# A change to a kernel

A Trainium2 kernel in raw Bass. Each change is traced through the code before it is run; then its result is given, and at the end why.

## The inputs

The reference program's inputs, by name, type and shape:

~~~text
x: float32 [96, 1024]
src: int32 [1632]
dst: int32 [1632]
edge_type_5: int32 [1632]
L0_gnn_edge_type_weights: float32 [4]
L0_gnn_wq: float32 [1024, 1024]
L0_gnn_bq: float32 [1024]
L0_gnn_wk: float32 [1024, 1024]
L0_gnn_bk: float32 [1024]
L0_gnn_wv: float32 [1024, 1024]
L0_gnn_bv: float32 [1024]
L0_gnn_wiq: float32 [1024, 1024]
L0_gnn_biq: float32 [1024]
L0_gnn_wik: float32 [1024, 1024]
L0_gnn_bik: float32 [1024]
L0_gnn_wiv: float32 [1024, 1024]
L0_gnn_biv: float32 [1024]
L0_gnn_wo: float32 [1024, 1024]
L0_gnn_bo: float32 [1024]
L1_gnn_W_self0: float32 [1024, 1024]
L1_gnn_W_neigh0: float32 [1024, 1024]
L1_gnn_b0: float32 [1024]
L1_gnn_W_self1: float32 [1024, 1024]
L1_gnn_W_neigh1: float32 [1024, 1024]
L1_gnn_b1: float32 [1024]
L2_gnn_W: float32 [1024, 1024]
L2_gnn_b: float32 [1024]
L3_gnn_W1: float32 [1024, 256]
L3_gnn_b1: float32 [256]
L3_gnn_W2: float32 [256, 1024]
L3_gnn_b2: float32 [1024]
~~~

## The kernel

This version passes the check below. Parts that the changes do not touch are left out, as marked.

~~~python
import concourse.bass as bass
from concourse import mybir
from contextlib import ExitStack
N, D, F = 96, 1024, 256
P = 128
KC = D // P
H, DH = 16, 64
NE, EC = 1632, 17
# ... lines 9 to 14 stand in the diff
TRI = 32768.0
UNITS, UNIT = 50, 2 * D
RAW, RING = 5, 10
DIRECT_UNITS = (20, 21, 22)
Q, K, V, Q2, K2, V2, O, SAGE0, SAGE1, GCN2, GCN3A, GCN3B = range(12)
# ... lines 20 to 28 stand in the diff
    count, out = [0] * 8, {}
    for t, (name, halves) in enumerate(EVENTS):
        for j in range(halves):
            b = 4 + 2 * (t % 2) + j
            count[b] += 1
            out[name, j] = (b, count[b])
    return out
FILL = bank_fills()
# ... lines 37 to 42 stand in the diff
for _name in ACT_HI:
    for _j in range(1 if _name == "gT" else 2):
        HI_COUNT[_name, _j] = len(HI_COUNT) + 1
def gnn_kernel(nc, x_in, weights, biases, edges, edge_w, out):
    f32, f32r, bf16, i32 = mybir.dt.float32, mybir.dt.float32r, mybir.dt.bfloat16, mybir.dt.int32
    ALU, ACT, AX = mybir.AluOpType, mybir.ActivationFunctionType, mybir.AxisListType
    ctx = ExitStack()
    with ctx:
        def sb(name, shape, dt=f32):
            return ctx.enter_context(nc.sbuf_tensor(name, shape, dt))
        def sem(name):
            return ctx.enter_context(nc.semaphore(name))
        raw = sb("raw", [P, RAW, 2, D])
        w_hi = sb("w_hi", [P, RING, D], f32r)
# ... lines 57 to 59 left out
        ev = sb("ev", [N, 2, D])
        a_hi = sb("a_hi", [P, 3, KC, N], f32r)
        a_lo = sb("a_lo", [P, 3, KC, N], f32r)
        vT = sb("vT", [P, KC, N])
        q2T = sb("q2T", [P, KC, N])
        k2T = sb("k2T", [P, KC, N])
        S = sb("S", [N, EC, N])
        PT = sb("PT", [N, EC, N])
        onehot = PT[:, :, :].rearrange("p c n -> p (c n)").bitcast(bf16).rearrange("p (k c n) -> p k c n", k=2, c=EC)
# ... lines 69 to 85 stand in the diff
        bcol = sb("bcol", [N, 12])
        edges_i = sb("edges_i", [N, 3, EC], i32)
        edges_f = sb("edges_f", [N, 3, EC])
        src, dst, typ = (edges_f[:, n, :] for n in range(3))
# ... lines 90 to 96 stand in the diff
        mterm = sb("mterm", [N, 3, N])
        mask = sb("mask", [N, N])
        ew = sb("ew", [N, 4])
        ews = sb("ews", [N, 4, 4])
        C = sb("C", [N, 2, N])
# ... lines 102 to 111 left out
        nmax = sb("nmax", [N, 2, H])
        rsum = sb("rsum", [N, 2, H])
        psum = [ctx.enter_context(nc.psum_tensor(f"bank{b}", [P, HB], f32)) for b in range(8)]
        x_loaded = [sem(f"x_loaded{j}") for j in range(2)]
        edges_loaded, biases_loaded, ew_loaded = sem("edges_loaded"), sem("biases_loaded"), sem("ew_loaded")
        raw_loaded = [sem(f"raw_loaded{r}") for r in range(RAW)]
        raw_used = [sem(f"raw_used{r}") for r in range(RAW)]
        hi_ready = sem("hi_ready")
        ring_free = sem("ring_free")
        full = [sem(f"full{b}") for b in range(8)]
        drained = [sem(f"drained{b}") for b in range(8)]
# ... lines 123 to 130 stand in the diff
        max_ready, exp_ready, probs_ready = sem("max_ready"), sem("exp_ready"), sem("probs_ready")
        pool_step, dve_step, act_step = sem("pool_step"), sem("dve_step"), sem("act_step")
        out_ready, stored = sem("out_ready"), sem("stored")
        def tcols(j):
            return slice(j * HC, (j + 1) * HC)
        def hcols(j):
            return slice(j * HB, (j + 1) * HB)
        def tview(b, rows=P, k=HC):
            return psum[b][0:rows, 0:k * N].rearrange("p (c n) -> p c n", n=N)
        block = ctx.enter_context(nc.Block())
        @block.sync
        def _(sp):
            for j in range(2):
                sp.dma_start(x[:, hcols(j)], x_in[:, hcols(j)]).then_inc(x_loaded[j], 16)
            def load(u, r):
                sp.dma_start(raw[:, r, :, :].rearrange("p c n -> p (c n)"), weights[u]).then_inc(raw_loaded[r], 16)
# ... lines 147 to 157 left out
        def _(pool):
            steps = [0]
            def step(ins):
                steps[0] += 1
                ins.then_inc(pool_step, 1)
                pool.wait_ge(pool_step, steps[0])
            g = nc.gpsimd
            step(g.memset(ident[:, :], 0.0))
# ... lines 166 to 182 stand in the diff
            step(g.tensor_copy(key[:, :], key_i[:, :]))
            pool.wait_ge(edges_loaded, 16)
            step(g.tensor_copy(edges_f[:, :, :], edges_i[:, :, :]))
            step(g.tensor_scalar(pair[:, :], src, float(N), 0.0, ALU.mult, ALU.add))
# ... lines 187 to 205 stand in the diff
            w = ews[:, 3, :]
            step(g.tensor_scalar(none, kind[:, :], 0.0, None, ALU.is_equal))
            step(g.tensor_tensor(on, none, ident[:, :], ALU.mult))
            step(g.tensor_tensor(off, none, on, ALU.subtract))
            step(g.tensor_scalar(off, off, NO_EDGE, 0.0, ALU.mult, ALU.add))
            step(g.tensor_scalar(on, on, w[:, 3:4], 0.0, ALU.mult, ALU.add))
            step(g.tensor_tensor(mask[:, :], off, on, ALU.add))
            for k, m in ((1, 3), (2, 0), (3, 1), (4, 2), (5, 3)):
                step(g.tensor_scalar(on, kind[:, :], float(k), w[:, m:m + 1], ALU.is_equal, ALU.mult))
# ... lines 215 to 220 left out
            g.tensor_tensor(A1T[:, :], C[:, 0, :], mdeg[:, 1, :], ALU.mult).then_inc(A1_ready, 1)
            pool.wait_ge(dis_ready, 1)
            for k, (cc, AT) in enumerate(((1, A2T), (0, A3T))):
                by = 1 - k
                step(g.tensor_tensor(atmp[:, 2 * k, :], C[:, cc, :], ident[:, :], ALU.add))
                step(g.tensor_tensor(atmp[:, 2 * k + 1, :], atmp[:, 2 * k, :], dis[:, 1, by * N:(by + 1) * N], ALU.mult))
                g.tensor_scalar(AT[:, :], atmp[:, 2 * k + 1, :], dis[:, 1, 2 * N + by:2 * N + by + 1], 0.0,
                                ALU.mult, ALU.add).then_inc(A23_ready, 1)
# ... lines 229 to 235 stand in the diff
                act.wait_ge(act_step, steps[0])
            def weights_hi(upto):
# ... lines 238 to 244 stand in the diff
                    a.activation(w_hi[:, s % RING, :], raw[:, u % RAW, c, :], ACT.Copy).then_inc(hi_ready, 1)
                    done[0] += 1
            def wait_full(key):
# ... lines 248 to 256 stand in the diff
                    a.activation(a_hi[:, slot, j * HC:j * HC + k, :], tview(b, k=k), ACT.Copy).then_inc(act_hi, 1)
            def transposed_out(name, j, tile):
                b = wait_full((name, j))
                a.activation(tile[:, tcols(j), :], tview(b), ACT.Copy).then_inc(drained[b], 1)
            def norm(layer):
                act.wait_ge(var_ready, layer + 1)
                a.activation(lnc[:, 0:1], mv[:, 1:2], ACT.Sqrt).then_inc(std_ready, 1)
                act.wait_ge(coef_ready, layer + 1)
                for j in range(2):
# ... lines 266 to 339 stand in the diff
            v = nc.vector
            steps, done = [0], [0]
            def step(ins):
                steps[0] += 1
                ins.then_inc(dve_step, 1)
                dve.wait_ge(dve_step, steps[0])
            def weights_lo(upto):
                while done[0] < min(upto, len(SPLIT)):
                    s = done[0]
                    u, c = divmod(SPLIT[s], 2)
                    dve.wait_ge(hi_ready, s + 1)
                    v.tensor_tensor(w_lo[:, s % RING, :], raw[:, u % RAW, c, :], w_hi[:, s % RING, :].bitcast(f32),
                                    ALU.subtract).then_inc(raw_used[u % RAW], 1)
                    done[0] += 1
            def wait_full(key):
                b, n = FILL[key]
                dve.wait_ge(full[b], n)
                return b
            def copy_out(i, j):
                b = wait_full((i, j))
                v.tensor_copy(ev[:, i % 2, hcols(j)], psum[b][0:N, :]).then_inc(drained[b], 1)
            def acts_lo(name, slot, halves=2, k=HC):
                for j in range(halves):
                    b, _ = FILL[name, j]
                    dve.wait_ge(act_hi, HI_COUNT[name, j])
                    v.tensor_tensor(a_lo[:, slot, j * HC:j * HC + k, :], tview(b, k=k),
                                    a_hi[:, slot, j * HC:j * HC + k, :].bitcast(f32), ALU.subtract)\
                        .then_inc(drained[b], 1)
            def transposed_out(name, j, tile):
                b = wait_full((name, j))
                v.tensor_copy(tile[:, tcols(j), :], tview(b)).then_inc(drained[b], 1)
            def residual(i):
                for j in range(2):
                    b = wait_full((i, j))
                    v.tensor_tensor(x[:, hcols(j)], psum[b][0:N, :], x[:, hcols(j)], ALU.add).then_inc(drained[b], 1)
                    dve.wait_ge(drained[b], FILL[i, j][1])
# ... lines 376 to 378 left out
                    else:
                        ins.then_inc(dve_step, 1)
                        steps[0] += 1
            def norm(layer):
                step(v.bn_aggr(mv[:, :], stats[:, :, :].rearrange("p a b -> p (a b)")))
                v.tensor_scalar(mv[:, 1:2], mv[:, 1:2], LN_EPS, None, ALU.add).then_inc(var_ready, 1)
                dve.wait_ge(std_ready, layer + 1)
# ... lines 386 to 467 stand in the diff
                b = wait_full((name, p % 2))
                heads = slice(4 * p, 4 * p + 4)
                v.scalar_tensor_tensor(S[:, heads, :], tview(b, N), SCALE,
                                       mask[:, :].unsqueeze(1).to_broadcast([N, 4, N]), ALU.mult, ALU.add)\
                    .then_inc(drained[b], 1)
                dve.wait_ge(drained[b], FILL[name, p % 2][1])
# ... lines 474 to 518 stand in the diff
            for j in range(2):
                b = wait_full((GCN3B, j))
                v.tensor_tensor(x[:, hcols(j)], psum[b][0:N, :], x[:, hcols(j)], ALU.add).then_inc(out_ready, 1)
        @block.tensor
        def _(pe):
            t = nc.tensor
            owed = [False]
            def refill(key):
                b, n = FILL[key]
                if n > 1:
                    pe.wait_ge(drained[b], n - 1)
                return b
            def wait_drained(key):
                b, n = FILL[key]
                pe.wait_ge(drained[b], n)
            def bias(i):
# ... lines 535 to 550 stand in the diff
                        wait_drained((ready, k // HC))
                    g = 2 * (FIRST_UNIT[i] + first) + k
                    u = g // 2
                    final = last and k == KC - 1
                    if u in DIRECT_UNITS:
                        pe.wait_ge(raw_loaded[u % RAW], 16 * (u // RAW + 1))
                        for j in range(2):
                            ins = t.matmul(psum[FILL[i, j][0]][0:N, :], vT[:, k, :], raw[:, u % RAW, g % 2, hcols(j)],
                                           start=False, stop=False)
                        ins.then_inc(raw_used[u % RAW], 1)
                        continue
                    s = PLACE[g]
                    r = s % RING
                    wait_split(g)
                    hi, lo = a_hi[:, slot, k, :], a_lo[:, slot, k, :]
                    order = ([(j, n) for j in range(2) for n in range(3)] if final else
                             [(0, 0), (1, 0), (0, 1), (1, 1), (0, 2), (1, 2)])
                    for j, n in order:
                        lhs, rhs = ((hi, w_hi), (hi, w_lo), (lo, w_hi))[n]
                        b = FILL[i, j][0]
                        ins = t.matmul(psum[b][0:N, :], lhs, rhs[:, r, hcols(j)], start=False, stop=final and n == 2)
                        if final and n == 2:
                            ins.then_inc(full[b], 1)
                    if final:
                        owed[0] = True
                    else:
                        ins.then_inc(ring_free, 1)
# ... lines 578 to 580 left out
            def transpose(name, tile, j):
# ... lines 582 to 585 left out
                ins.then_inc(full[b], 1)
            def aggregate(name, tile, AT, halves=2, k=HC):
                for j in range(halves):
# ... lines 589 to 593 left out
                    ins.then_inc(full[b], 1)
            def transpose_result(name, i):
                for j in range(2):
                    wait_drained((i, j))
                    transpose(name, ev[:, i % 2, :], j)
            def compare_pairs(name, p):
                c0, c1 = PIECES[p]
                b = refill((name, p % 2))
                o = psum[b][0:N, 0:(c1 - c0) * N]
                t.matmul(o, ones[:, :], diag[:, c0:c1, :].rearrange("p c n -> p (c n)"), start=True, stop=False)
                t.matmul(o.rearrange("p (c n) -> p c n", n=N), ident_b[:, :],
                         tri_b[:, :].unsqueeze(1).to_broadcast([N, c1 - c0, N]), start=False, stop=True)\
                    .then_inc(full[b], 1)
            def pair_keys(name, p):
                c0, c1 = PIECES[p]
                b = refill((name, p % 2))
                for c in range(c0, c1):
# ... lines 611 to 669 stand in the diff
            product(V2, 0, "vT", begin=1, end=2, last=False)
            for e in range(2):
                wait_drained(("q2T", e))
                wait_drained(("k2T", e))
                for j in range(2):
                    b = refill((f"scores{e}", j))
                    for c in range(HC):
                        rows, kk = slice(DH * j, DH * j + DH), HC * e + c
                        ins = t.matmul(psum[b][0:N, c * N:(c + 1) * N], q2T[rows, kk, :], k2T[rows, kk, :],
                                       start=True, stop=True)
                    ins.then_inc(full[b], 1)
            product(V2, 0, "vT", begin=2)
            bias(O)
            for p in range(4):
# ... lines 684 to 688 left out
                ins.then_inc(full[b], 1)
            for e in range(2):
                wait_drained((V2, e))
                for j in range(2):
                    wait_drained((f"probsT{e}", j))
                b = refill(("headsT", e))
                for c in range(HC):
                    for j in range(2):
                        head = 2 * (HC * e + c) + j
                        ins = t.matmul(psum[b][DH * j:DH * j + DH, c * N:(c + 1) * N],
                                       ev[:, V2 % 2, head * DH:(head + 1) * DH], PT[:, 8 * e + 4 * j + c, :],
                                       start=True, stop=True)
# ... lines 701 to 706 stand in the diff
            pe.wait_ge(A1_ready, 1)
            aggregate("mean1T", h, A1T)
            product(SAGE0, 2, "h1T", last=False, end=4)
            pe.wait_ge(A23_ready, 1)
            b = refill(("rowsum", 0))
            t.matmul(psum[b][0:12, 0:N], bcol[:, :], A2T[:, :], start=True, stop=True).then_inc(full[b], 1)
# ... lines 713 to 727 stand in the diff
            b = FILL[GCN3A, 0][0]
            for k in range(KC):
                g = 2 * FIRST_UNIT[GCN3A] + k // 4
                if k % 4 == 0:
                    wait_drained(("h3T", k // HC))
                    wait_split(g)
                r, c = PLACE[g] % RING, slice((k % 4) * F, (k % 4 + 1) * F)
                for n, (lhs, rhs) in enumerate(((a_hi, w_hi), (a_hi, w_lo), (a_lo, w_hi))):
                    ins = t.matmul(psum[b][0:N, 0:F], lhs[:, 1, k, :], rhs[:, r, c], start=False,
                                   stop=(k == KC - 1 and n == 2))
            ins.then_inc(full[b], 1)
            bias(GCN3B)
            wait_drained((GCN3A, 0))
# ... lines 741 to 744 left out
            for j in range(2):
# ... lines 746 to 751 left out
                ins.then_inc(full[b], 1)
# ... lines 753 to 758 left out
def kernel(**inputs):
# ... lines 760 to 763 left out
    for name, transposed in WEIGHTS:
        w = np.asarray(inputs[name])
        w = w.T if transposed else w
        rows, cols = w.shape
# ... lines 768 to 770 left out
    biases = np.zeros((12, D), np.float32)
# ... lines 772 to 786 left out
~~~

## The check

Each version is built for the chip and then run in the instruction-level simulator with its race detector on. The run must end, and the outputs must be finite and agree with the reference within bounds. A version can fail by a data race, a semaphore race, a deadlock, NaN or inf, wrong values, a read of memory that it has not written, or a refusal by the build. The simulator fills memory that was never written with NaN and refuses most reads of bytes that still belong to an earlier tile.

## Change 1, to the kernel above

~~~diff
--- before.py
+++ after.py
@@ -9,6 +9,7 @@
 HB = D // 2
 HC = KC // 2
 TW = HC * N
+SR, BR = 44, 76
 LN_EPS = 1e-5
 SCALE = 1.0 / DH ** 0.5
 NO_EDGE = -1.0e30
@@ -20,9 +21,10 @@
 FIRST_UNIT = {Q: 0, K: 4, V: 8, Q2: 12, K2: 16, V2: 20, O: 24, SAGE0: 28, SAGE1: 36, GCN2: 44, GCN3A: 48, GCN3B: 49}
 SPLIT = [g for g in range(2 * UNITS) if g // 2 not in DIRECT_UNITS]
 PLACE = {g: s for s, g in enumerate(SPLIT)}
+BY_DVE = 1
 BEFORE = {i: sum(g < 2 * u for g in SPLIT) for i, u in FIRST_UNIT.items()}
-EVENTS = [("h0T", 2), ("qT", 2), ("eqA", 2), ("eqB", 2), ("kT", 2), ("keyA", 2), ("keyB", 2), ("vT", 2), ("counts", 1),
-          ("degrees", 1), ("q2T", 2), ("k2T", 2), ("scores0", 2), ("scores1", 2), ("probsT0", 2), ("probsT1", 2),
+EVENTS = [("h0T", 2), ("eqA", 2), ("eqB", 2), ("qT", 2), ("voids", 1), ("kT", 2), ("keyA", 2), ("keyB", 2),
+          ("counts", 1), ("vT", 2), ("degrees", 1), ("q2T", 2), ("k2T", 2), ("scores0", 2), ("scores1", 2), ("probsT0", 2), ("probsT1", 2),
           ("headsT", 2), ("h1T", 2), ("mean1T", 2), ("rowsum", 1), ("hiddenT", 2), ("mean2T", 2), ("h2T", 2),
           ("h3T", 2), ("gT", 1)]
 def bank_fills():
@@ -37,6 +39,7 @@
 for _i in range(12):
     for _j in range(2):
         FILL[_i, _j] = (2 * (_i % 2) + _j, _i // 2 + 1)
+WARM = {"h0T": 18, "h1T": 14, "hiddenT": 2, "h2T": 14, "h3T": 14}
 PIECES = [(0, 5), (5, 9), (9, 13), (13, 17)]
 ACT_HI = ["h0T", "qT", "kT", "vT", "headsT", "h1T", "mean1T", "hiddenT", "mean2T", "h2T", "h3T", "gT"]
 HI_COUNT = {}
@@ -69,17 +72,17 @@
         oh_src, oh_dst = onehot[:, 0], onehot[:, 1]
         diag = S
         oh_key = sb("oh_key", [N, EC, N], bf16)
-        same = sb("same", [N, 5, N], bf16)
-        b_hi = sb("b_hi", [12, D], f32r)
-        b_lo = sb("b_lo", [12, D], f32r)
-        b_raw = ev[0:12, 1, :]
-        sel = sb("sel", [12, 12, N], f32r)
-        sel_f = S[0:12, 0:12, :]
-        rs_hi = sb("rs_hi", [12, N], f32r)
-        rs_lo = sb("rs_lo", [12, N], f32r)
+        same = oh_key
+        b_parts = sb("b_parts", [BR, D], f32r)
+        b_raw = ev[0:BR, 1, :]
+        sel = sb("sel", [SR, 12, N], f32r)
+        sel_f = S[0:SR, 0:12, :]
+        rs = sb("rs", [BR, N], f32r)
+        warm = sb("warm", [P, HB], bf16)
         ident = sb("ident", [N, N])
         ident_b = sb("ident_b", [N, N], bf16)
         ones = sb("ones", [N, N])
+        ones_b = sb("ones_b", [N, 1], bf16)
         tri_b = sb("tri_b", [N, N], bf16)
         iota_i = sb("iota_i", [N, N], i32)
         iota_f = sb("iota_f", [N, N])
@@ -90,7 +93,7 @@
         pair = sb("pair", [N, EC])
         key_i = sb("key_i", [N, EC], i32)
         key = sb("key", [N, EC])
-        dup = sb("dup", [N, EC])
+        live = sb("live", [N, EC])
         kmax = sb("kmax", [N, 4, N])
         kind_i = sb("kind_i", [N, 2, N], i32)
         kind = sb("kind", [N, N])
@@ -123,8 +126,10 @@
         act_hi = sem("act_hi")
         normed = sem("normed")
         var_ready, std_ready, coef_ready = sem("var_ready"), sem("std_ready"), sem("coef_ready")
-        bias_hi, bias_lo, sel_ready, ident_ready = sem("bias_hi"), sem("bias_lo"), sem("sel_ready"), sem("ident_ready")
-        diag_ready, dup_ready, onehots_ready, keys_ready = sem("diag_ready"), sem("dup_ready"), sem("onehots_ready"), sem("keys_ready")
+        cleared, bias_hi, bias_lo = sem("cleared"), sem("bias_hi"), sem("bias_lo")
+        warm_ready, sel_f_ready, sel_ready, ident_ready = sem("warm_ready"), sem("sel_f_ready"), sem("sel_ready"), sem("ident_ready")
+        diag_ready, tri_ready, live_ready = sem("diag_ready"), sem("tri_ready"), sem("live_ready")
+        onehots_ready, keys_ready = sem("onehots_ready"), sem("keys_ready")
         kind_ready, ew_ready, mask_ready = sem("kind_ready"), sem("ew_ready"), sem("mask_ready")
         mdeg_ready, sdeg_ready, dis_ready = sem("mdeg_ready"), sem("sdeg_ready"), sem("dis_ready")
         A1_ready, A23_ready = sem("A1_ready"), sem("A23_ready")
@@ -166,17 +171,18 @@
             g.affine_select(out=ident[:, :], in_=ident[:, :], compare_op=ALU.not_equal, fill=1.0, base=0,
                             pattern=[[-1, N]], channel_multiplier=1).then_inc(ident_ready, 1)
             step(g.memset(sel_f, 0.0))
-            step(g.affine_select(out=sel_f, in_=sel_f, compare_op=ALU.not_equal, fill=1.0, base=0,
-                                 pattern=[[1, 12], [0, N]], channel_multiplier=-1))
-            g.tensor_copy(sel[:, :, :], sel_f).then_inc(sel_ready, 1)
-            pool.wait_ge(ident_ready, 1)
-            step(g.tensor_copy(ident_b[:, :], ident[:, :]))
-            step(g.memset(ones[:, :], 1.0))
-            step(g.affine_select(out=tri_b[:, :], in_=ones[:, :], compare_op=ALU.is_ge, fill=0.0, base=0,
-                                 pattern=[[-1, N]], channel_multiplier=1))
-            step(g.tensor_scalar(tri_b[:, :], tri_b[:, :], TRI, 1.0, ALU.mult, ALU.mult))
-            step(g.memset(bcol[:, :], 0.0))
-            step(g.memset(bcol[:, GCN2:GCN2 + 1], 1.0))
+            for base in (0, 32):
+                ins = g.affine_select(out=sel_f, in_=sel_f, compare_op=ALU.not_equal, fill=1.0, base=base,
+                                      pattern=[[1, 12], [0, N]], channel_multiplier=-1)
+                if base == 0:
+                    step(ins)
+                else:
+                    ins.then_inc(sel_f_ready, 1)
+            pool.wait_ge(bias_hi, 1)
+            pool.wait_ge(sel_f_ready, 1)
+            g.tensor_tensor(b_parts[32:SR, :], b_raw[32:SR, :], b_parts[32:SR, :].bitcast(f32), ALU.subtract)\
+                .then_inc(bias_lo, 1)
+            pool.wait_ge(bias_lo, 1)
             step(g.iota(iota_i[:, :], [[1, N]], base=0, channel_multiplier=0))
             step(g.tensor_copy(iota_f[:, :], iota_i[:, :]))
             step(g.iota(key_i[:, :], [[8, EC]], base=1, channel_multiplier=0))
@@ -187,19 +193,26 @@
             step(g.tensor_tensor(pair[:, :], pair[:, :], dst, ALU.add))
             step(g.tensor_tensor(key[:, :], key[:, :], typ, ALU.add))
             pool.wait_ge(sel_ready, 1)
+            pool.wait_ge(ident_ready, 1)
             g.tensor_tensor(diag[:, :, :], ident[:, :].unsqueeze(1).to_broadcast([N, EC, N]),
                             pair[:, :].unsqueeze(2).to_broadcast([N, EC, N]), ALU.mult).then_inc(diag_ready, 1)
+            step(g.tensor_copy(ident_b[:, :], ident[:, :]))
+            step(g.memset(ones[:, :], 1.0))
+            step(g.tensor_copy(ones_b[:, :], ones[:, 0:1]))
+            step(g.affine_select(out=tri_b[:, :], in_=ones[:, :], compare_op=ALU.is_ge, fill=0.0, base=0,
+                                 pattern=[[1, N]], channel_multiplier=-1))
+            g.tensor_scalar(tri_b[:, :], tri_b[:, :], TRI, 1.0, ALU.mult, ALU.mult).then_inc(tri_ready, 1)
+            step(g.memset(bcol[:, :], 0.0))
+            step(g.memset(bcol[:, GCN2:GCN2 + 1], 1.0))
             for c in range(EC):
                 g.tensor_scalar(oh_src[:, c, :], iota_f[:, :], src[:, c:c + 1], None, ALU.is_equal)\
                     .then_inc(onehots_ready, 1)
                 g.tensor_scalar(oh_dst[:, c, :], iota_f[:, :], dst[:, c:c + 1], None, ALU.is_equal)\
                     .then_inc(onehots_ready, 1)
-            pool.wait_ge(dup_ready, 4)
-            step(g.tensor_scalar(dup[:, :], dup[:, :], -1.0, 1.0, ALU.mult, ALU.add))
-            step(g.tensor_tensor(key[:, :], key[:, :], dup[:, :], ALU.mult))
-            for c in range(EC):
-                g.tensor_scalar(oh_key[:, c, :], iota_f[:, :], dst[:, c:c + 1], key[:, c:c + 1], ALU.is_equal, ALU.mult)\
-                    .then_inc(keys_ready, 1)
+            pool.wait_ge(onehots_ready, 2 * EC)
+            pool.wait_ge(live_ready, 1)
+            g.tensor_tensor(oh_key[:, :, :], oh_dst, live[:, :].unsqueeze(2).to_broadcast([N, EC, N]), ALU.mult)\
+                .then_inc(keys_ready, 1)
             pool.wait_ge(kind_ready, 1)
             pool.wait_ge(ew_ready, 1)
             none, off, on = (mterm[:, n, :] for n in range(3))
@@ -229,7 +242,7 @@
         @block.scalar
         def _(act):
             a = nc.scalar
-            steps, done = [0], [0]
+            steps, done = [0], [BY_DVE]
             def step(ins):
                 steps[0] += 1
                 ins.then_inc(act_step, 1)
@@ -238,7 +251,7 @@
                 while done[0] < min(upto, len(SPLIT)):
                     s = done[0]
                     u, c = divmod(SPLIT[s], 2)
-                    if c == 0 or s == 0:
+                    if c == 0 or s == BY_DVE:
                         act.wait_ge(raw_loaded[u % RAW], 16 * (u // RAW + 1))
                     if s >= RING:
                         act.wait_ge(ring_free, s - RING + 1)
@@ -248,9 +261,11 @@
                 b, n = FILL[key]
                 act.wait_ge(full[b], n)
                 return b
-            def copy_out(i, j, func=ACT.Copy, cols=HB):
-                b = wait_full((i, j))
-                a.activation(ev[:, i % 2, j * HB:j * HB + cols], psum[b][0:N, 0:cols], func).then_inc(drained[b], 1)
+            def copy_out(i, halves=(0, 1), func=ACT.Copy, cols=HB):
+                for j in halves:
+                    b = wait_full((i, j))
+                    a.activation(ev[:, i % 2, j * HB:j * HB + cols], psum[b][0:N, 0:cols], func)\
+                        .then_inc(drained[b], 1)
             def acts_hi(name, slot, halves=2, k=HC):
                 for j in range(halves):
                     b = wait_full((name, j))
@@ -266,74 +281,78 @@
                     a.activation(h[:, hcols(j)], x[:, hcols(j)], ACT.Relu, bias=lnc[:, 2:3], scale=lnc[:, 1:2])\
                         .then_inc(normed, 1)
             act.dma_start(edges_i[:, :, :], edges).then_inc(edges_loaded, 16)
-            act.dma_start(b_raw, biases).then_inc(biases_loaded, 16)
             act.dma_start(ew[:, :], edge_w.to_broadcast([N, 4])).then_inc(ew_loaded, 16)
+            act.wait_ge(cleared, 1)
+            for p in (0, 32, 64):
+                act.dma_start(b_raw[p:p + 12, :], biases).then_inc(biases_loaded, 16)
+            act.wait_ge(biases_loaded, 48)
+            a.activation(b_parts[:, :], b_raw, ACT.Copy).then_inc(bias_hi, 1)
+            act.wait_ge(sel_f_ready, 1)
+            a.activation(sel[:, :, :], sel_f, ACT.Copy).then_inc(sel_ready, 1)
             norm(0)
-            act.wait_ge(biases_loaded, 16)
-            a.activation(b_hi[:, :], b_raw, ACT.Copy).then_inc(bias_hi, 1)
             acts_hi("h0T", 0)
             weights_hi(BEFORE[K] + 2)
-            copy_out(Q, 0)
-            weights_hi(BEFORE[K] + 4)
+            copy_out(Q)
+            weights_hi(BEFORE[V])
             acts_hi("qT", 1)
             weights_hi(BEFORE[V] + 2)
-            copy_out(K, 0)
-            weights_hi(BEFORE[V] + 4)
+            copy_out(K)
+            weights_hi(BEFORE[Q2])
             acts_hi("kT", 2)
-            weights_hi(BEFORE[Q2] + 1)
-            copy_out(V, 0)
-            weights_hi(BEFORE[Q2] + 3)
+            weights_hi(BEFORE[Q2] + 2)
+            copy_out(V)
+            act.wait_ge(ew_loaded, 16)
+            step(a.activation(ews[:, 0, :], ew[:, :], ACT.Abs))
+            step(a.activation(ews[:, 1, :], ews[:, 0, :], ACT.Exp, scale=-1.0))
+            step(a.activation(ews[:, 2, :], ews[:, 1, :], ACT.Ln, bias=1.0))
+            weights_hi(BEFORE[K2])
             b = wait_full(("vT", 0))
             a.activation(vT[:, 0:4, :], tview(b), ACT.Copy).then_inc(drained[b], 1)
             b = wait_full(("vT", 1))
             step(a.activation(vT[:, 4:6, :], tview(b)[:, 0:2, :], ACT.Copy))
             a.activation(a_hi[:, 0, 6:8, :], tview(b)[:, 2:4, :], ACT.Copy).then_inc(act_hi, 2)
-            act.wait_ge(ew_loaded, 16)
-            step(a.activation(ews[:, 0, :], ew[:, :], ACT.Abs))
-            step(a.activation(ews[:, 1, :], ews[:, 0, :], ACT.Exp, scale=-1.0))
-            step(a.activation(ews[:, 2, :], ews[:, 1, :], ACT.Ln, bias=1.0))
-            weights_hi(BEFORE[K2] + 1)
-            copy_out(Q2, 0)
-            weights_hi(BEFORE[K2] + 4)
+            weights_hi(BEFORE[K2] + 2)
+            copy_out(Q2)
+            weights_hi(BEFORE[V2])
             transposed_out("q2T", 0, q2T)
-            weights_hi(BEFORE[V2])
-            copy_out(K2, 0)
+            transposed_out("q2T", 1, q2T)
+            weights_hi(BEFORE[V2] + 1)
+            copy_out(K2)
             transposed_out("k2T", 0, k2T)
-            weights_hi(BEFORE[V2] + 1)
+            weights_hi(BEFORE[V2] + 2)
             for p in range(4):
                 act.wait_ge(max_ready, p + 1)
                 for hh in range(4 * p, 4 * p + 4):
-                    ins = a.activation(S[:, hh, :], S[:, hh, :], ACT.Exp, bias=nmax[:, 1, hh:hh + 1],
-                                       accum_out=rsum[:, 0, hh:hh + 1])
-                    ins.then_inc(exp_ready, 1)
-            weights_hi(BEFORE[O])
-            copy_out(V2, 0)
+                    a.activation(S[:, hh, :], S[:, hh, :], ACT.Exp, bias=nmax[:, 1, hh:hh + 1],
+                                 accum_out=rsum[:, 0, hh:hh + 1]).then_inc(exp_ready, 1)
+                weights_hi(BEFORE[O] + p)
+            copy_out(V2, (0,))
             for p in (0, 2):
                 b = wait_full((f"probsT{p // 2}", p % 2))
                 a.activation(PT[:, 4 * p:4 * p + 4, :], tview(b, N), ACT.Copy).then_inc(drained[b], 1)
             acts_hi("headsT", 1)
-            weights_hi(BEFORE[SAGE0])
+            weights_hi(BEFORE[SAGE0] + 3)
             norm(1)
-            weights_hi(BEFORE[SAGE0] + 1)
+            weights_hi(BEFORE[SAGE0] + 4)
             acts_hi("h1T", 2)
             acts_hi("mean1T", 0)
             b, n = FILL["degrees", 0]
             act.wait_ge(drained[b], n)
             a.activation(dis[:, 0, :], deg[:, :], ACT.Sqrt).then_inc(sdeg_ready, 1)
-            weights_hi(BEFORE[SAGE1])
-            copy_out(SAGE0, 0, ACT.Relu)
-            weights_hi(BEFORE[SAGE1] + 1)
+            weights_hi(BEFORE[SAGE1] + 3)
+            copy_out(SAGE0, (0,), ACT.Relu)
+            weights_hi(BEFORE[SAGE1] + 3)
             acts_hi("hiddenT", 1)
             acts_hi("mean2T", 2)
-            weights_hi(BEFORE[GCN2])
+            weights_hi(BEFORE[GCN2] + 3)
             norm(2)
-            weights_hi(BEFORE[GCN2] + 1)
+            weights_hi(BEFORE[GCN2] + 4)
             acts_hi("h2T", 0)
-            weights_hi(BEFORE[GCN3A])
+            weights_hi(BEFORE[GCN3A] + 3)
             norm(3)
             acts_hi("h3T", 1)
             weights_hi(len(SPLIT))
-            copy_out(GCN3A, 0, ACT.Relu, F)
+            copy_out(GCN3A, (0,), ACT.Relu, F)
             acts_hi("gT", 2, 1, 2)
         @block.vector
         def _(dve):
@@ -386,82 +405,77 @@
                 step(v.reciprocal(lnc[:, 1:2], lnc[:, 0:1]))
                 v.scalar_tensor_tensor(lnc[:, 2:3], mv[:, 0:1], -1.0, lnc[:, 1:2], ALU.mult, ALU.mult)\
                     .then_inc(coef_ready, 1)
+            v.memset(warm[:, :], 0.0).then_inc(warm_ready, 1)
+            v.memset(b_raw, 0.0).then_inc(cleared, 1)
+            v.memset(rs[:, :].bitcast(f32), 0.0).then_inc(cleared, 1)
             for j in range(2):
                 dve.wait_ge(x_loaded[j], 16)
                 step(v.bn_stats(stats[:, j, :], x[:, hcols(j)]))
             norm(0)
-            dve.wait_ge(bias_hi, 1)
-            v.tensor_tensor(b_lo[:, :], b_raw, b_hi[:, :].bitcast(f32), ALU.subtract).then_inc(bias_lo, 1)
+            dve.wait_ge(raw_loaded[0], 16)
+            for s in range(BY_DVE):
+                v.tensor_copy(w_hi[:, s, :], raw[:, 0, s, :]).then_inc(hi_ready, 1)
+            weights_lo(BY_DVE)
             acts_lo("h0T", 0)
-            weights_lo(BEFORE[K] + 2)
-            dve.wait_ge(bias_lo, 1)
-            copy_out(Q, 1)
             weights_lo(BEFORE[K] + 4)
-            acts_lo("qT", 1)
-            def mark_voids(p):
+            def mark_same(name, p):
                 c0, c1 = PIECES[p]
-                b = wait_full((("eqA", "eqB")[p // 2], p % 2))
-                v.tensor_tensor(same[:, 0:c1 - c0, :], tview(b, N, c1 - c0),
+                b = wait_full((name, p % 2))
+                v.tensor_tensor(same[:, c0:c1, :], tview(b, N, c1 - c0),
                                 pair[:, c0:c1].unsqueeze(2).to_broadcast([N, c1 - c0, N]), ALU.is_equal)\
                     .then_inc(drained[b], 1)
-                dve.wait_ge(drained[b], FILL[(("eqA", "eqB")[p // 2], p % 2)][1])
-                v.reduce_max(dup[:, c0:c1], same[:, 0:c1 - c0, :], AX.X).then_inc(dup_ready, 1)
-                dve.wait_ge(dup_ready, p + 1)
-            weights_lo(BEFORE[K] + 5)
             dve.wait_ge(diag_ready, 1)
-            mark_voids(0)
-            mark_voids(1)
-            weights_lo(BEFORE[K] + 7)
-            mark_voids(2)
-            mark_voids(3)
-            weights_lo(BEFORE[V] + 2)
-            copy_out(K, 1)
-            weights_lo(BEFORE[V] + 4)
+            mark_same("eqA", 0)
+            mark_same("eqA", 1)
+            weights_lo(BEFORE[K] + 6)
+            mark_same("eqB", 2)
+            mark_same("eqB", 3)
+            weights_lo(BEFORE[V])
+            acts_lo("qT", 1)
+            weights_lo(BEFORE[V] + 3)
+            b = wait_full(("voids", 0))
+            v.tensor_scalar(live[:, :], psum[b][0:N, 0:EC], 0.0, None, ALU.is_equal).then_inc(drained[b], 1)
+            dve.wait_ge(drained[b], FILL["voids", 0][1])
+            v.tensor_tensor(live[:, :], live[:, :], key[:, :], ALU.mult).then_inc(live_ready, 1)
+            weights_lo(BEFORE[Q2])
             acts_lo("kT", 2)
-            def last_keys(p):
+            def last_keys(name, p):
                 c0, c1 = PIECES[p]
-                b = wait_full((("keyA", "keyB")[p // 2], p % 2))
+                b = wait_full((name, p % 2))
                 v.tensor_reduce(out=kmax[:, p, :], in_=tview(b, N, c1 - c0).rearrange("p c d -> p d c"), axis=AX.X,
                                 op=ALU.max).then_inc(drained[b], 1)
-            weights_lo(BEFORE[V] + 6)
-            last_keys(0)
-            last_keys(1)
-            weights_lo(BEFORE[V] + 7)
-            last_keys(2)
-            last_keys(3)
+            weights_lo(BEFORE[Q2] + 4)
+            last_keys("keyA", 0)
+            last_keys("keyA", 1)
+            weights_lo(BEFORE[Q2] + 5)
+            last_keys("keyB", 2)
+            last_keys("keyB", 3)
             for p in range(4):
                 b, n = FILL[("keyA", "keyB")[p // 2], p % 2]
                 dve.wait_ge(drained[b], n)
-            weights_lo(BEFORE[Q2] + 1)
-            copy_out(V, 1)
             step(v.tensor_tensor(kmax[:, 0:2, :], kmax[:, 0:2, :], kmax[:, 2:4, :], ALU.max))
             step(v.tensor_tensor(kmax[:, 0, :], kmax[:, 0, :], kmax[:, 1, :], ALU.max))
             step(v.tensor_copy(kind_i[:, 0, :], kmax[:, 0, :]))
             step(v.tensor_scalar(kind_i[:, 1, :], kind_i[:, 0, :], 7, None, ALU.bitwise_and))
             v.tensor_copy(kind[:, :], kind_i[:, 1, :]).then_inc(kind_ready, 1)
-            weights_lo(BEFORE[Q2] + 3)
+            dve.wait_ge(act_step, 3)
+            v.scalar_tensor_tensor(ews[:, 3, :], ew[:, :], 0.0, ews[:, 2, :], ALU.max, ALU.add).then_inc(ew_ready, 1)
+            weights_lo(BEFORE[Q2] + 7)
+            b = wait_full(("counts", 0))
+            v.tensor_copy(C[:, :, :], tview(b, N, 2)).then_inc(drained[b], 1)
+            weights_lo(BEFORE[K2])
             b, _ = FILL["vT", 1]
             dve.wait_ge(act_hi, HI_COUNT["vT", 1])
             v.tensor_tensor(a_lo[:, 0, 6:8, :], tview(b)[:, 2:4, :], a_hi[:, 0, 6:8, :].bitcast(f32), ALU.subtract)\
                 .then_inc(drained[b], 1)
-            dve.wait_ge(act_step, 4)
-            v.scalar_tensor_tensor(ews[:, 3, :], ew[:, :], 0.0, ews[:, 2, :], ALU.max, ALU.add).then_inc(ew_ready, 1)
-            weights_lo(BEFORE[Q2] + 6)
-            b = wait_full(("counts", 0))
-            v.tensor_copy(C[:, :, :], tview(b, N, 2)).then_inc(drained[b], 1)
-            weights_lo(BEFORE[K2] + 1)
-            copy_out(Q2, 1)
-            weights_lo(BEFORE[K2] + 2)
+            weights_lo(BEFORE[K2] + 4)
             b = wait_full(("degrees", 0))
             step(v.tensor_scalar(mdeg[:, 0, :], psum[b][0:N, 0:N], 1.0, None, ALU.max))
             v.reciprocal(mdeg[:, 1, :], mdeg[:, 0, :]).then_inc(mdeg_ready, 1)
             v.tensor_scalar(deg[:, :], psum[b][0:N, 0:2 * N + 2], 1.0, None, ALU.add).then_inc(drained[b], 1)
-            weights_lo(BEFORE[K2] + 4)
-            transposed_out("q2T", 1, q2T)
-            weights_lo(BEFORE[V2])
-            copy_out(K2, 1)
+            weights_lo(BEFORE[V2] + 1)
             transposed_out("k2T", 1, k2T)
-            weights_lo(BEFORE[V2] + 1)
+            weights_lo(BEFORE[V2] + 2)
             dve.wait_ge(mask_ready, 1)
             for p in range(4):
                 name = f"scores{p // 2}"
@@ -474,45 +488,48 @@
                 step(v.reduce_max(nmax[:, 0, heads], S[:, heads, :], AX.X))
                 v.tensor_scalar(nmax[:, 1, heads], nmax[:, 0, heads], -1.0, None, ALU.mult).then_inc(max_ready, 1)
             for p in range(4):
+                weights_lo(BEFORE[O] + p)
                 heads = slice(4 * p, 4 * p + 4)
                 dve.wait_ge(exp_ready, 4 * p + 4)
                 step(v.reciprocal(rsum[:, 1, heads], rsum[:, 0, heads]))
                 v.tensor_tensor(S[:, heads, :], S[:, heads, :],
                                 rsum[:, 1, heads].unsqueeze(2).to_broadcast([N, 4, N]), ALU.mult)\
                     .then_inc(probs_ready, 1)
-            weights_lo(BEFORE[O])
+            weights_lo(BEFORE[O] + 3)
             copy_out(V2, 1)
             for p in (1, 3):
                 b = wait_full((f"probsT{p // 2}", p % 2))
                 v.tensor_copy(PT[:, 4 * p:4 * p + 4, :], tview(b, N)).then_inc(drained[b], 1)
             acts_lo("headsT", 1)
-            weights_lo(BEFORE[SAGE0])
+            weights_lo(BEFORE[SAGE0] + 2)
             residual(O)
             norm(1)
-            weights_lo(BEFORE[SAGE0] + 1)
+            weights_lo(BEFORE[SAGE0] + 4)
             acts_lo("h1T", 2)
             acts_lo("mean1T", 0)
             dve.wait_ge(sdeg_ready, 1)
             v.reciprocal(dis[:, 1, :], dis[:, 0, :]).then_inc(dis_ready, 1)
-            weights_lo(BEFORE[SAGE0] + 6)
+            weights_lo(BEFORE[SAGE0] + 8)
             b = wait_full(("rowsum", 0))
-            step(v.tensor_copy(rs_hi[:, :], psum[b][0:12, 0:N]))
-            v.tensor_tensor(rs_lo[:, :], psum[b][0:12, 0:N], rs_hi[:, :].bitcast(f32), ALU.subtract)\
+            for p in (0, 32):
+                step(v.tensor_copy(rs[p:p + 12, :], psum[b][0:12, 0:N]))
+            v.tensor_tensor(rs[64:76, :], psum[b][0:12, 0:N], rs[0:12, :].bitcast(f32), ALU.subtract)\
                 .then_inc(drained[b], 1)
-            weights_lo(BEFORE[SAGE1])
+            weights_lo(BEFORE[SAGE1] + 2)
             b = wait_full((SAGE0, 1))
             v.tensor_scalar(ev[:, SAGE0 % 2, hcols(1)], psum[b][0:N, :], 0.0, None, ALU.max).then_inc(drained[b], 1)
-            weights_lo(BEFORE[SAGE1] + 1)
+            weights_lo(BEFORE[SAGE1] + 3)
             acts_lo("hiddenT", 1)
             acts_lo("mean2T", 2)
-            weights_lo(BEFORE[GCN2])
+            weights_lo(BEFORE[GCN2] + 2)
             residual(SAGE1)
             norm(2)
-            weights_lo(BEFORE[GCN2] + 1)
+            weights_lo(BEFORE[GCN2] + 4)
             acts_lo("h2T", 0)
-            weights_lo(BEFORE[GCN3A])
+            weights_lo(BEFORE[GCN3A] + 2)
             residual(GCN2)
             norm(3)
+            weights_lo(BEFORE[GCN3A] + 3)
             acts_lo("h3T", 1)
             weights_lo(len(SPLIT))
             acts_lo("gT", 2, 1, 2)
@@ -535,16 +552,21 @@
                 halves, cols = (1, F) if i == GCN3A else (2, HB)
                 for j in range(halves):
                     b = refill((i, j))
-                    terms = [(sel[:, i, :], b_hi), (sel[:, i, :], b_lo)]
                     if i == GCN2:
                         if j == 0:
                             wait_drained(("rowsum", 0))
-                        terms = [(rs_hi[:, :], b_hi), (rs_hi[:, :], b_lo), (rs_lo[:, :], b_hi)]
-                    for n, (lhs, rhs) in enumerate(terms):
-                        ins = t.matmul(psum[b][0:N, 0:cols], lhs, rhs[:, j * HB:j * HB + cols], start=(n == 0), stop=False)
-                        if owed[0]:
-                            ins.then_inc(ring_free, 1)
-                            owed[0] = False
+                        lhs, rows = rs[:, :], BR
+                    else:
+                        lhs, rows = sel[:, i, :], SR
+                    ins = t.matmul(psum[b][0:N, 0:cols], lhs, b_parts[0:rows, j * HB:j * HB + cols], start=True,
+                                   stop=False)
+                    if owed[0]:
+                        ins.then_inc(ring_free, 1)
+                        owed[0] = False
+            def keep_warm(name, count):
+                b = refill((name, 0))
+                for _ in range(count):
+                    t.matmul(psum[b][0:N, :], warm[:, 0:N], warm[:, :], start=True, stop=True)
             def product(i, slot, ready, first=0, last=True, begin=0, end=KC):
                 for k in range(begin, end):
                     if k % HC == 0:
@@ -611,59 +633,69 @@
                     ins = t.matmul(psum[b][0:N, (c - c0) * N:(c - c0 + 1) * N], oh_src[:, c, :], oh_key[:, c, :],
                                    start=True, stop=True)
                 ins.then_inc(full[b], 1)
+            pe.wait_ge(warm_ready, 1)
+            keep_warm("h0T", WARM["h0T"])
+            pe.wait_ge(sel_ready, 1)
+            pe.wait_ge(bias_lo, 1)
+            bias(Q)
             pe.wait_ge(ident_ready, 1)
             for j in range(2):
                 pe.wait_ge(normed, j + 1)
                 transpose("h0T", h, j)
-            pe.wait_ge(sel_ready, 1)
-            pe.wait_ge(bias_lo, 1)
-            bias(Q)
             product(Q, 0, "h0T")
             bias(K)
             product(K, 0, "h0T", end=2, last=False)
-            transpose_result("qT", Q)
-            product(K, 0, "h0T", begin=2, end=4, last=False)
             pe.wait_ge(diag_ready, 1)
+            pe.wait_ge(tri_ready, 1)
             for p in (0, 1):
                 compare_pairs("eqA", p)
-            product(K, 0, "h0T", begin=4, end=6, last=False)
+            product(K, 0, "h0T", begin=2, end=4, last=False)
             for p in (2, 3):
                 compare_pairs("eqB", p)
+            product(K, 0, "h0T", begin=4, end=6, last=False)
+            transpose_result("qT", Q)
             product(K, 0, "h0T", begin=6)
             bias(V)
-            product(V, 0, "h0T", end=2, last=False)
+            product(V, 0, "h0T", end=1, last=False)
+            for p, name in enumerate(("eqA", "eqA", "eqB", "eqB")):
+                wait_drained((name, p % 2))
+            b = refill(("voids", 0))
+            for c in range(EC):
+                ins = t.matmul(psum[b][0:N, c:c + 1], same[:, c, :], ones_b[:, :], start=True, stop=True)
+            ins.then_inc(full[b], 1)
+            product(V, 0, "h0T", begin=1, end=6, last=False)
             transpose_result("kT", K)
-            product(V, 0, "h0T", begin=2, end=4, last=False)
-            pe.wait_ge(onehots_ready, 2 * EC)
-            pe.wait_ge(keys_ready, EC)
-            for p in (0, 1):
-                pair_keys("keyA", p)
-            product(V, 0, "h0T", begin=4, end=6, last=False)
-            for p in (2, 3):
-                pair_keys("keyB", p)
             product(V, 0, "h0T", begin=6)
             bias(Q2)
             product(Q2, 1, "qT", end=2, last=False)
-            transpose_result("vT", V)
-            product(Q2, 1, "qT", begin=2, end=4, last=False)
+            pe.wait_ge(onehots_ready, 2 * EC)
+            pe.wait_ge(keys_ready, 1)
+            for p in (0, 1):
+                pair_keys("keyA", p)
+            product(Q2, 1, "qT", begin=2, end=3, last=False)
+            for p in (2, 3):
+                pair_keys("keyB", p)
+            product(Q2, 1, "qT", begin=3, end=4, last=False)
             b = refill(("counts", 0))
             for n, (lhs, rhs) in enumerate(((oh_src, oh_dst), (oh_dst, oh_src))):
                 for c in range(EC):
                     ins = t.matmul(psum[b][0:N, n * N:(n + 1) * N], lhs[:, c, :], rhs[:, c, :], start=(c == 0),
                                    stop=(c == EC - 1))
             ins.then_inc(full[b], 1)
-            product(Q2, 1, "qT", begin=4)
+            product(Q2, 1, "qT", begin=4, end=6, last=False)
+            transpose_result("vT", V)
+            product(Q2, 1, "qT", begin=6)
             bias(K2)
-            product(K2, 2, "kT", end=1, last=False)
+            product(K2, 2, "kT", end=2, last=False)
             wait_drained(("counts", 0))
             b = refill(("degrees", 0))
             for n in range(2):
                 t.matmul(psum[b][0:N, n * N:(n + 1) * N], ones[:, :], C[:, n, :], start=True, stop=True)
                 ins = t.matmul(psum[b][0:N, 2 * N + n:2 * N + n + 1], C[:, n, :], ones[:, 0:1], start=True, stop=True)
             ins.then_inc(full[b], 1)
-            product(K2, 2, "kT", begin=1, end=2, last=False)
+            product(K2, 2, "kT", begin=2, end=6, last=False)
             transpose_result("q2T", Q2)
-            product(K2, 2, "kT", begin=2)
+            product(K2, 2, "kT", begin=6)
             bias(V2)
             product(V2, 0, "vT", end=1, last=False)
             transpose_result("k2T", K2)
@@ -701,6 +733,7 @@
                 ins.then_inc(full[b], 1)
             product(O, 1, "headsT")
             bias(SAGE0)
+            keep_warm("h1T", WARM["h1T"])
             for j in range(2):
                 pe.wait_ge(normed, 2 + j + 1)
                 transpose("h1T", h, j)
@@ -713,15 +746,18 @@
             product(SAGE0, 2, "h1T", last=False, begin=4)
             product(SAGE0, 0, "mean1T", first=4)
             bias(SAGE1)
+            keep_warm("hiddenT", WARM["hiddenT"])
             transpose_result("hiddenT", SAGE0)
             aggregate("mean2T", ev[:, SAGE0 % 2, :], A1T)
             product(SAGE1, 1, "hiddenT", last=False)
             product(SAGE1, 2, "mean2T", first=4)
             bias(GCN2)
+            keep_warm("h2T", WARM["h2T"])
             pe.wait_ge(normed, 6)
             aggregate("h2T", h, A2T)
             product(GCN2, 0, "h2T")
             bias(GCN3A)
+            keep_warm("h3T", WARM["h3T"])
             pe.wait_ge(A23_ready, 2)
             pe.wait_ge(normed, 8)
             aggregate("h3T", h, A3T)
~~~

### Trace

1. The diff, in order.
- Constants: SR=44, BR=76, BY_DVE=1, WARM; EVENTS reordered with "voids" added, which moves fills of banks 4 to 7.
- Buffers: `same` aliases `oh_key`. `b_parts` [76,1024] replaces b_hi and b_lo. `sel` has 44 rows, and `rs` [76,96] replaces rs_hi and rs_lo. `warm`, `ones_b` and `live` are new.
- Semaphores: cleared, warm_ready, sel_f_ready, tri_ready and live_ready are new.
- Pool: sel_f gets two diagonals, Pool makes the low bias rows, tri is flipped, and one multiply builds oh_key.
- ACT: `done` starts at BY_DVE; three bias DMAs; sel copied here; new weights_hi limits.
- DVE: clears; splits weight 0 itself, incrementing hi_ready; mark_same; live; new weights_lo limits.
- PE: one bias matmul per half, keep_warm, a voids matmul, reordered products.

2. Bias layout. Is every row of the 44-row contraction written and right? `v.memset(b_raw, 0.0)` clears 76 rows; ACT waits `cleared` at 1, loads rows 0-11, 32-43 and 64-75, waits 48, and copies all 76 rows. DVE increments cleared for b_raw first and rs second, so 1 means b_raw. Pool replaces rows 32-43 by raw minus high after bias_hi. `affine_select` with base 0 puts ones at p=i, and base 32 at p=32+i. The sum is high plus low. Rows 12-31 are zero on both sides. For GCN2, rs is high, high, low at 0, 32, 64 against high, low, high: the same three products as before. The starts 0, 32 and 64 are quadrant starts. In `rs[64:76]` the two inputs are one PSUM and one SBUF, so the two-SBUF-input rule is not involved.

3. S reuse. ACT reads sel_f after sel_f_ready, and Pool writes diag (=S) only after sel_ready. PE waits sel_ready and bias_lo. b_raw is ev slot 1; copy_out(K) comes after product K, which follows bias_lo. Ordered.

4. Duplicates. tri keeps TRI where n>=p, so equality survives only for p>n. The voids matmul sums over p, so column c, row n counts later equal edges. live is (count == 0) times key. Keys stay small: 8*16+1 plus the type, exact in bf16. `same` is oh_key: PE waits all four eq drains before reading, DVE waits full before making live, and Pool waits live_ready before overwriting. PE then waits keys_ready at 1. No gap there.

5. Banks. By event index: h0T 4/5, eqA 6/7, eqB 4/5, qT 6/7, voids 4, kT 6/7, keyA 4/5, keyB 6/7, counts 4, vT 6/7, degrees 4. PE issues in this order, and each refill waits n-1. keep_warm refills the bank of the following event and is followed by that event's PE writes, so drain counts agree. HI_COUNT order h0T, qT, kT, vT matches ACT.

6. Deadlock through the ring. Weight s needs ring_free at s-9.
- First: weights_hi(10) needs none, and product Q uses 0-7.
- Then weights_hi(16): s=15 needs 6, and Q plus bias(K) give 8. DVE reaches 12, takes eqA, reaches 14, takes eqB, then 16. PE needs 10 before eqA, 12 before eqB, 14 before qT.
- Middle: ACT reaches 26 (s=25 needs 16, owed by bias(V)), copies V, then goes on to 32. DVE waits 28 before keyA and 29 before keyB; PE needs 26 and 27 there.
- V2: BEFORE[V2]=40, BEFORE[O]=42. s=44 is unit 25 in raw slot 0, freed by direct unit 20; ring_free 35 is met with K2 done at 40.
- Late: s=68 needs 59 inside SAGE0 (50-65). All close on the printed lines; wait_split is left out.

7. act_step. The three ews steps now precede the vT step, and DVE waits 3. ACT has no earlier step call, so 3 is exactly the Ln.

8. hi_ready. It used to be incremented by ACT alone. Now DVE runs `v.tensor_copy(w_hi[:, s, :], raw[:, 0, s, :]).then_inc(hi_ready, 1)` for s=0, then `dve.wait_ge(hi_ready, s + 1)`, that is at least 1, before reading w_hi slot 0. ACT starts at s=1, waits raw_loaded[0] at 16, writes slot 1 and increments the same hi_ready. Does anything order ACT's first increment after DVE's?

9. ACT's waits before that point are cleared, biases_loaded, sel_f_ready, var_ready, coef_ready, and full for h0T. coef_ready comes from DVE's norm(0), which precedes its copy. full for h0T comes from PE, whose waits are warm_ready, sel_ready, bias_lo, ident_ready and normed. None follows DVE's copy of weight 0. raw_loaded[0] releases both engines alike, and s=1 is below RING, so ring_free is not consulted. The two increments are concurrent.

10. What follows: the value 1 can come from DVE's copy or from ACT's s=1 activation. In the latter case DVE passes its wait while its own copy may be in flight and subtracts from slot 0. The Trainium skill's VectorE page says DRAIN does not make a same-engine read-after-write safe, so that wait carries the dependence. From s=1 on, a wait for 2 needs both increments, so only the first wait is ambiguous.

11. Do other shared semaphores behave likewise? drained is shared by ACT and DVE, but one fill per bank is separated by PE's n-1 wait. raw_used mixes DVE and PE on different units of a slot, apart by the reload, though the load's wait lines are left out. cleared and bias_lo each have one engine.

12. Remaining places. SBUF falls: b_lo (4 KiB) and same go, while warm adds 1 KiB. warm is written before warm_ready. The rs memset is followed on the same queue by later copies behind many waits.

13. Weighing. Layout, banks, ring and duplicates hold. The one fault is the hi_ready wait at 1, which two unordered increments from DVE and ACT can meet. In a typical timing DVE may well be first and the values right, so only a check of ordering would show it, with the slot 0 data race as its consequence. The forecast is a semaphore race, with some doubt over whether the detector reports it.

Verdict before the run: it fails with a semaphore race (chance of passing: 33 in 100).

### Result

The version failed with a semaphore race.

~~~text
SemaphoreRace: Activation (I-271) increments semaphore 115:hi_ready from 1 to 2 and is not ordered after DVE (I-639)'s wait for it >= 1, which can be met by DVE (I-637) (incremented it to 1) and also by this update: on hardware the wait may pass after either.
~~~

## Trying a fix

Steps 8 to 10 found it: I-637 is DVE's copy of weight 0, I-639 the subtract behind the wait for hi_ready >= 1, and I-271 ACT's activation for s=1. ACT's first increment has to be ordered after DVE's, which a wait in weights_hi supplies.

~~~diff
--- before.py
+++ after.py
@@ -252,4 +252,6 @@
                     s = done[0]
                     u, c = divmod(SPLIT[s], 2)
+                    if s == BY_DVE:
+                        act.wait_ge(hi_ready, BY_DVE)
                     if c == 0 or s == BY_DVE:
                         act.wait_ge(raw_loaded[u % RAW], 16 * (u // RAW + 1))
~~~

ACT's first increment of hi_ready now follows the DVE increment that the wait counts, so the value 1 comes from DVE alone. ACT's new wait can be met only by DVE's copy. No cycle forms: that copy needs coef_ready and raw_loaded[0], and ACT has already passed the std_ready increment on which norm(0) depends. Counts and space stay as they were. A second fault behind this one, perhaps in a left-out line, is the remaining risk. Chance of passing: 84 in 100.

The patched version passed the check.

The run confirms the order that the wait in `weights_hi` adds; it was not made on a chip. The patch cures the fault and keeps `BY_DVE = 1`, but ACT's pass for s=1 can no longer overlap DVE's copy of weight 0. The forecast's "that copy needs coef_ready" is inexact: DVE itself raises `coef_ready` in `norm(0)`, after waiting for `std_ready`. No other printed place needs the same repair.

## Why change 1 failed

Short of the total that can have landed, a count of equal increments names its items only if the increments that it leaves out are ordered after those that it counts. With `done = [0]`, ACT made them all in order, so s+1 named weight s.

A chip could be harmed: had ACT's increment come first, the subtraction could read `w_hi` slot 0 before the copy landed. Where the weights arrive early, ACT's work on h0T makes that order less likely; where `raw_loaded[0]` comes last, it releases both engines together. Neither was run on a chip.

The trace in hindsight. Steps 8 to 10 decided it: two producers of `hi_ready`, ACT's waits listed, and the wait for 1 found ambiguous. One sentence of step 10 is false: a wait for 2 does not need both increments, since ACT's increments for s=1 and s=2 can also make 2 while DVE's copy is in flight. Any value of 2 still proves weight 1 complete, so only slot 0 is left unproven, and the verdict stands. The recount agrees: BEFORE[K]=8, s=15 needs 6, s=25 needs 16, BEFORE[V2]=40, BEFORE[O]=42, s=68 needs 59, and the bank list for h0T to degrees. The result settles the doubt of step 13: the detector does report the race. Step 6 leans on the unprinted `wait_split`, and step 11 on the unprinted wait in the load. The pass of the patched version supports the ring, bank and bias reasoning in the simulator only. Step 13 calls the slot 0 data race a consequence; the message does not report one. No second independent fault was named.

To carry over. When part of a numbered series of work moves to another engine but keeps incrementing the same semaphore, check each wait on that count for whether the other engine's next increment can meet it first, even where the waiting engine made the first item itself.
